# A change to a kernel

A Trainium2 kernel in raw Bass. Each change is traced through the code before it is run; then its result is given, and at the end why.

## The inputs

From the reference program:

~~~python
kernel_name = 'mk_macaron_d1_jaxref_r8_1d2403'
_drawn_inputs = setup_inputs
def setup_inputs(seed: int=0):
    np.random.seed(seed)
    _w = jnp.asarray
    def _L0_attn_setup():
        import jax, jax.numpy as jnp
        import numpy as np
        FP32_EPS = 1.1920929e-07
        def rms_norm(x):
            return x * jax.lax.rsqrt(jnp.mean(x * x, axis=-1, keepdims=True) + FP32_EPS)
        key = jax.random.key(seed)
        k1, k2, k3, k4 = jax.random.split(key, 4)
        n_embd, n_qkv = (128, 128)
        B, T = (4, 1024)
        def casted_init(k, out_f, in_f):
            s = 3.0 ** 0.5 * in_f ** (-0.5)
            return jax.random.uniform(k, (out_f, in_f), jnp.float32, -s, s)
        return {'x': jax.random.normal(k1, (B, T, n_embd), jnp.float32), 'w_qkv': casted_init(k2, 3 * n_qkv, n_embd), 'w_swiglu': casted_init(k3, 2 * n_embd, n_qkv), 'w_out': casted_init(k4, n_embd, n_embd)}
    _L0_attn_in = _L0_attn_setup()
    def _L0_ffn_setup():
        import jax, jax.numpy as jnp
        import numpy as np
        B, S, D, F, E, NS, K = (2, 128, 128, 512, 8, 8, 2)
        FS = F // NS
        key = jax.random.key(seed)
        ks = jax.random.split(key, 8)
        scale = 0.02
        return {'hidden_states': jax.random.normal(ks[0], (B, S, D), jnp.float32), 'gate_W': jax.random.normal(ks[1], (E, D), jnp.float32) * scale, 'w1_e': jax.random.normal(ks[2], (E, D, F), jnp.float32) * scale, 'w3_e': jax.random.normal(ks[3], (E, D, F), jnp.float32) * scale, 'w2_e': jax.random.normal(ks[4], (E, F, D), jnp.float32) * scale, 'w1_s': jax.random.normal(ks[5], (NS, D, FS), jnp.float32) * scale, 'w3_s': jax.random.normal(ks[6], (NS, D, FS), jnp.float32) * scale, 'w2_s': jax.random.normal(ks[7], (NS, FS, D), jnp.float32) * scale}
    _L0_ffn_in = _L0_ffn_setup()
    _d = {'L0_attn_x': _L0_attn_in['x'], 'L0_attn_w_qkv': _L0_attn_in['w_qkv'], 'L0_attn_w_swiglu': _L0_attn_in['w_swiglu'], 'L0_attn_w_out': _L0_attn_in['w_out'], 'L0_ffn_gate_W': _L0_ffn_in['gate_W'], 'L0_ffn_w1_e': _L0_ffn_in['w1_e'], 'L0_ffn_w3_e': _L0_ffn_in['w3_e'], 'L0_ffn_w2_e': _L0_ffn_in['w2_e'], 'L0_ffn_w1_s': _L0_ffn_in['w1_s'], 'L0_ffn_w3_s': _L0_ffn_in['w3_s'], 'L0_ffn_w2_s': _L0_ffn_in['w2_s']}
    _x0 = _d['L0_attn_x']
    _d['L0_attn_x'] = jax.random.normal(jax.random.fold_in(jax.random.key(seed), 1), (16, 256, 128), dtype=_x0.dtype)
    del _x0
    return _d
def setup_inputs(seed=0):
    import zlib
    import numpy as np
    out = dict(_drawn_inputs(seed))
    spreads = {}
    factors = {'L0_attn_w_qkv': 5.879,
     'L0_attn_w_swiglu': 5.195,
     'L0_attn_w_out': 5.105,
     'L0_ffn_gate_W': 8.0,
     'L0_ffn_w1_e': 8.0,
     'L0_ffn_w3_e': 8.0,
     'L0_ffn_w2_e': 8.0,
     'L0_ffn_w1_s': 8.0,
     'L0_ffn_w3_s': 8.0,
     'L0_ffn_w2_s': 8.0}
    for name, (base, spread) in spreads.items():
        noise = np.random.default_rng([zlib.crc32(name.encode()), seed]).standard_normal(out[name].shape)
        drawn = base * np.exp(spread * noise) if base else spread * noise
        out[name] = jnp.asarray(drawn.astype(out[name].dtype))
    for name, factor in factors.items():
        out[name] = (out[name] * factor).astype(out[name].dtype)
    return out
~~~

## The kernel

This version passes the check below. Parts that the changes do not touch are left out, as marked.

~~~python
import concourse.bass as bass
from concourse import mybir
from contextlib import ExitStack
P = 128
D = 128
NT = 4096
TILES = NT // P
E = 8
TOPK = 2
F = 512
FT = F // P
CH = 4
CHUNKS = TILES // CH
SEQ = 256
BATCHES = NT // SEQ
TB = SEQ // P
PT = 2
PAIR = PT * P
PAIRS = TOPK * NT // PAIR + E - 1
RUN = PT * PAIRS
TILES_R = RUN
GT = 4
GROUPS = -(-RUN // GT)
LAST = RUN - GT * (GROUPS - 1)
RING = 3
SEND_LAG = RING + 2
BATCH = 4
DEEP = 4
BATCHES_P = TOPK * TILES // BATCH
ROW = D + TOPK
LN_EPS = 1e-5
# ... lines 32 to 39 stand in the diff
TAKEN = [sum(e.values()) for e in EARLY]
RANK_STEP = [5, 3]
# ... lines 42 to 48 stand in the diff
SUM_STEP = {31: 0, 33: 1, 34: 2}
SUM_LAG = 1
POOL_STAGES = [("qkv_rsqrt", 5), ("residual", 5), ("at_rsqrt", 3), ("mean_square", 4), ("add_routed", 1)]
DVE_STAGES = [("at_normalise", 4), ("at_aggregate", 3), ("gate_g", 8), ("at_statistics", 2), ("gate_u", 8),
              ("invert", 6), ("scale_q", 6), ("weigh_v", 5), ("attend", 6), ("add_attention", 9)]
# ... lines 54 to 86 left out
def pipelined(eng, stages, count, unroll, guard=2, at=None, straight=False):
    deepest = max(d for _, d in stages)
    head = count if straight else -(-(deepest + guard) // unroll) * unroll
    def static(k):
        if at and k in at:
            at[k]()
        for stage, d in stages:
            i = k - d
            if 0 <= i < count:
                stage(Step.of(i, unroll))
    for k in range(min(head, count)):
        static(k)
    if count > head:
        with eng.Fori(0, (count - head) // unroll) as r:
            for u in range(unroll):
                for stage, d in stages:
                    k = head + u - d
                    stage(Step(r + k // unroll, k % unroll, unroll, k))
    for k in range(count, count + deepest):
        static(k)
class Chain:
    def __init__(self, eng, sem):
        self.eng, self.sem, self.n = eng, sem, 0
# ... lines 110 to 113 left out
def macaron(nc, x, w_qkvT, w_swigluT, w_outT, gateT, w1_e, w3_e, w2_e, w1_s, w3_s, w2_s, out):
    ctx = ExitStack()
    with ctx:
        def sb(name, shape, dt=fp32):
            return ctx.enter_context(nc.sbuf_tensor(name, shape, dt))
        def ps(name, shape, dt=fp32):
            return ctx.enter_context(nc.psum_tensor(name, shape, dt))
        def sem(name):
            return ctx.enter_context(nc.semaphore(name))
        tokens = nc.dram_tensor("tokens", [NT, ROW], fp32, kind="Internal").ap()
        results = nc.dram_tensor("results", [(TOPK * TILES + TILES_R) * P, D], fp32, kind="Internal").ap()
        def overlaid(*groups):
            handles = {}
            for group in groups[:-1]:
                with ExitStack() as lent:
                    for name, shape, dt in group:
                        handles[name] = lent.enter_context(nc.sbuf_tensor(name, shape, dt))
            for name, shape, dt in groups[-1]:
# ... lines 132 to 141 stand in the diff
        W13S, W13SL = memory["W13S"], memory["W13SL"]
        W2S = sb("W2S", [P, FT, D])
        GATE = sb("GATE", [P, P])
        WQKV = sb("WQKV", [P, 3 * D])
        WSW = sb("WSW", [P, 2 * D])
# ... lines 147 to 150 left out
        before = sb("before", [P, P], bf16)
        ones16 = sb("ones16", [P, P], bf16)
        rev_e = sb("rev_e", [P, E])
        not_first = sb("not_first", [P, E, TILES])
        pair_no = sb("pair_no", [P, PAIRS])
# ... lines 156 to 164 left out
        row_a = sb("row_a", [P, TILES])
        row_b = sb("row_b", [P, TILES])
        second = sb("second", [P, TILES])
        second_exp = sb("second_exp", [P, TILES])
        chosen_rows = sb("chosen_rows", [P, E], bf16)
        pair_bits = sb("pair_bits", [P, 2, E], i32)
        npair = sb("npair", [P, E])
        tend = sb("tend", [P, E])
        tstart = sb("tstart", [P, E])
        base = sb("base", [P, E])
        pair_e = sb("pair_e", [P, PAIRS])
        w_off = sb("w_off", [P, PAIRS], i32)
        posf = sb("posf", [P, TOPK, TILES])
        pos = sb("pos", [P, TOPK, TILES], i32)
        pos_bits = sb("pos_bits", [P, 2, TOPK, TILES], i32)
        pos_part = sb("pos_part", [P, 2, TOPK * TILES])
        is_choice = sb("is_choice", [P, TOPK, TILES_R])
        gate_parts = sb("gate_parts", [P, 2, GT, TOPK])
        gate = sb("gate", [P, RING, GT])
# ... lines 184 to 195 left out
        memory = overlaid(
            [("xTH", [P, 2, GT, P], fp32r), ("xTL", [P, 2, GT, P], fp32r)],
            [(name, [P, TILES, E], fp32) for name in ("logit", "prob", "cand", "onehot0", "onehot1", "pick")] +
            [(name, [P, E, TILES], fp32) for name in ("chosen", "cum")] +
            [("pair_cmp", [P, PAIRS, E], fp32)])
        xTH = memory["xTH"]
# ... lines 202 to 205 left out
        onehot = [memory[f"onehot{k}"] for k in range(TOPK)]
# ... lines 207 to 210 left out
        memory = overlaid(
            [("hT", [P, 2, FT, PAIR], fp32),
             ("yout", [P, 2, GT, D], fp32)],
            [("XN", [P, TILES, ROW], fp32)])
        hT = memory["hT"]
        yout = memory["yout"]
        XN = memory["XN"]
        memory = overlaid(
            [("Y", [P, 4, TOPK, TB, D], fp32), ("XNT", [P, NT], fp32)],
            [("hs", [P, 2, FT, CH * P], fp32),
             ("at_place", [P, DEEP, BATCH, P], bf16),
             ("in_tile", [P, DEEP, BATCH, TILES_R], bf16),
             ("pair", [P, DEEP, BATCH, 2, TILES_R], bf16),
             ("silu", [P, 2, F], fp32)])
        Y = memory["Y"]
        XNT = memory["XNT"]
        hs = memory["hs"]
        silu = memory["silu"]
        at_place = memory["at_place"]
        in_tile = memory["in_tile"]
        pair = memory["pair"]
        memory = overlaid(
            [("xn", [P, 2, TB, D], fp32),
# ... lines 234 to 237 left out
             ("den", [P, 2, TB, D], fp32),
             ("rec", [P, 2, TB, D], fp32),
             ("ysc", [P, 2, TB, D], fp32),
             ("ya", [P, 2, TB, D], fp32),
             ("yT", [P, 2, TB * P], fp32),
# ... lines 243 to 255 stand in the diff
        sq = memory["sq"]
        wkv = memory["wkv"]
        tq = memory["tq"]
        den = memory["den"]
        rec = memory["rec"]
        ysc = memory["ysc"]
        ya = memory["ya"]
        yT = memory["yT"]
        tg = memory["tg"]
        ag = memory["ag"]
        ha = memory["ha"]
# ... lines 267 to 274 stand in the diff
        psT = ps("psT", [P, 512])
        psY = ps("psY", [P, 512])
        x_in = [sem(f"x_in{c}") for c in range(CHUNKS)]
        small_in = sem("small_in")
        experts_in = sem("experts_in")
# ... lines 280 to 288 stand in the diff
        ln_stat = sem("ln_stat")
        ln_scaled = sem("ln_scaled")
        xn_done = sem("xn_done")
        xnT_psum = sem("xnT_psum")
        xnT_done = sem("xnT_done")
# ... lines 294 to 304 left out
        w_off_done = sem("w_off_done")
# ... lines 306 to 308 left out
        place_made = sem("place_made")
# ... lines 310 to 313 left out
        u_full = sem("u_full")
        silu_done = sem("silu_done")
        h_done = sem("h_done")
        sh_full = sem("sh_full")
        sh_added = sem("sh_added")
# ... lines 319 to 325 stand in the diff
        y_psum = sem("y_psum")
        y_done = sem("y_done")
        y_part = sem("y_part")
        y_sent = [sem(f"y_sent{p}") for p in range(2)]
        y_in = [sem(f"y_in{p}") for p in range(4)]
# ... lines 331 to 367 left out
        last_y = [psY, psT]
        block = ctx.enter_context(nc.Block())
        CONSTS = 13
        SHARED = CHUNKS * FT
        front = [chunks * FT for chunks in FRONT]
        def shared_at(l, k):
            return l * (SHARED + RUN) + (k if k < front[l] else RUN + k)
        first_routed = [l * (SHARED + RUN) + front[l] for l in range(2)]
        def fetched(l, g):
            turn = l * GROUPS + g
            short = sum(1 for n in range(turn % RING, turn + 1, RING) if n % GROUPS == GROUPS - 1)
            return 16 * (GT * (turn // RING + 1) - (GT - LAST) * short)
        def slot(l, g):
            return (l * GROUPS + g) % RING
        def sent(l, par, groups):
            whole = l * GROUPS // 2 + groups
            short = 0 if par != (GROUPS - 1) % 2 else l + (1 if groups == GROUPS // 2 else 0)
# ... lines 385 to 396 left out
        results_v = results[0:TOPK * NT, :].rearrange("(k p i) d -> p k i d", k=TOPK, p=P)
        @block.sync
        def _(sp):
# ... lines 400 to 405 left out
            for dst, src in ((W13[:, 0, :], w1_e), (W13[:, 1, :], w3_e), (W2[:, :], w2_e)):
                sp.dma_start(dst, src).then_inc(experts_in, 16)
            for dst, src in ((WQKV[:, :], w_qkvT), (WSW[:, :], w_swigluT), (WOUT[:, :], w_outT)):
                sp.dma_start(dst, src).then_inc(attn_in, 16)
            for l in range(2):
                def keep_tokens(s):
                    sp.wait_ge(gates_done, l + 1)
                    sp.wait_ge(xn_done, s.i + (l * CHUNKS + 1))
                    chunk = bass.ds(s.i * CH, CH)
                    sp.dma_start(tokens_v[:, chunk, :], XN[:, chunk, :]).then_inc(tokens_out, 16)
                pipelined(sp, [(keep_tokens, 0)], CHUNKS, 2)
                for p in range(2):
                    sp.wait_ge(y_sent[p], sent(l, p, GROUPS // 2))
                if l == 1:
                    for c in range(CHUNKS):
                        chunk = slice(c * CH, (c + 1) * CH)
                        for k in range(TOPK):
                            sp.dma_start(YF[:, k, chunk, :], results_v[:, k, chunk, :]).then_inc(yf_in[c], 16)
# ... lines 424 to 435 left out
                def load_results(s):
                    if s.past(4):
                        sp.wait_ge(routed_added, s.i - 3)
                    for k in range(TOPK):
                        sp.dma_start(Y[:, s.u % 4, k, :, :], results_v[:, k, bass.ds(s.i * TB, TB), :])\
                          .then_inc(y_in[s.u % 4], 16)
                pipelined(sp, [(load_results, 0)], BATCHES, 4, straight=True)
        @block.gpsimd
        def _(pool):
# ... lines 445 to 461 left out
            pool.iota(own_row[:, :], pattern=[[P, TILES_R]], base=TOPK * NT + 1, channel_multiplier=1,
# ... lines 463 to 467 left out
            pool.iota(rev_e[:, :], pattern=[[-1, E]], base=E, channel_multiplier=0,
                      allow_small_or_imprecise_dtypes=True).then_inc(consts, 1)
            pool.iota(pair_no[:, :], pattern=[[1, PAIRS]], base=0, channel_multiplier=0,
# ... lines 471 to 476 left out
            def add_routed(s):
                xs = X[:, bass.ds(s.i * TB, TB), :]
                pool.wait_ge(y_in[s.u % 4], 16 * TOPK * (s.over(4) + 1))
                if s.first == 0:
                    pool.wait_ge(sh_added, FRONT[0])
                if s.first == FRONT[0] * CH // TB:
                    pool.wait_ge(sh_added, CHUNKS)
                pool.tensor_tensor(xs, xs, Y[:, s.u % 4, 0, :, :], ALU.add).then_inc(add_link, 1)
                wait_apart(pool, add_link, s.i + 1)
                pool.tensor_tensor(xs, xs, Y[:, s.u % 4, 1, :, :], ALU.add).then_inc(routed_added, 1)
            for l in range(2):
                def low_xnT(s):
                    wait_apart(pool, xnT_high, s.i + (l * CHUNKS + 1))
                    chunk = bass.ds(s.i * CH * P, CH * P)
                    pool.tensor_tensor(XNTL[:, chunk], XNT[:, chunk], XNTH[:, chunk].bitcast(fp32), ALU.subtract)\
                        .then_inc(xnT_split, 1)
                def low_shared():
                    pool.wait_ge(ws_high, 1)
                    pool.tensor_tensor(W13SL[:, :, :], W13S[:, :, :], W13SH[:, :, :].bitcast(fp32), ALU.subtract)\
                        .then_inc(ws_split, 1)
                for c in range(CHUNKS + LOW_LAG[l]):
                    if c < CHUNKS and (l == 0 or c >= POOL_AHEAD):
                        scale_ln(l, Step.of(c, 2))
                    if l == 0 and c == 3:
# ... lines 501 to 513 stand in the diff
                def fetch_row(g, t):
                    if t == 0 and g >= RING:
                        pool.wait_ge(xT_done, GROUPS * l + g - RING + 1)
                    tile = g * GT + t
                    pool.indirect_dma_start(
                        rows[:, slot(l, g), t, :], None, tokens,
                        bass.IndirectOffsetOnAxis(ap=source[:, tile:tile + 1], axis=0))\
                        .then_inc(rows_in[slot(l, g)], 16)
                def send_result(g, t):
                    last = g == GROUPS - 1
                    if last and t == 0:
                        pool.wait_ge(y_sent[g % 2], sent(l, g % 2, GROUPS // 2 - 1))
                    if last and t < LAST - 1:
                        pool.wait_ge(y_part, (LAST - 1) * l + t + 1)
                    elif last or t == 0:
                        pool.wait_ge(y_done, GROUPS * l + g + 1)
                    tile = g * GT + t
                    pool.indirect_dma_start(
                        results, bass.IndirectOffsetOnAxis(ap=target[:, tile:tile + 1], axis=0),
                        yout[:, g % 2, t, :], None).then_inc(y_sent[g % 2], 16)
                for g in range(GROUPS + SEND_LAG):
                    for t in range(GT):
                        if g * GT + t < RUN:
                            fetch_row(g, t)
                        if 0 <= (g - SEND_LAG) * GT + t < RUN:
# ... lines 539 to 556 left out
                def residual(s):
                    wait_apart(pool, xn_ready, s.i + 1)
                    xs = X[:, bass.ds(s.i * TB, TB), :]
# ... lines 560 to 571 left out
                if l == 0:
# ... lines 573 to 579 left out
                    pipelined(pool, [(stages[n], d) for n, d in POOL_STAGES], BATCHES, 4, straight=True,
                              at={k: scale_ahead(chunks) for k, chunks in LN_STEPS.items() if k < POOL_END})
        @block.vector
        def _(dve):
# ... lines 584 to 587 left out
            TE = [P, TILES, E]
            ET = [P, E, TILES]
# ... lines 590 to 605 left out
            def normalise(l, s):
                dve.wait_ge(ln_scaled, s.i + (l * CHUNKS + 1))
                for t in range(CH):
                    i = dve.tensor_scalar(XN[:, s.i * CH + t, 0:D], X[:, s.i * CH + t, :],
                                          ln_mv[:, s.u % 2, t, 0:1], ln_rstd[:, s.u % 2, t:t + 1],
                                          ALU.subtract, ALU.mult)
                i.then_inc(xn_done, 1)
            for l in range(2):
                def gated(hidden, s, turn):
                    dve.wait_ge(silu_done, turn + 1)
                    dve.wait_ge(u_full, turn + 1)
                    dve.tensor_tensor(hidden, silu[:, s.u % 2, :], psU[:, s.u % 2, :], ALU.mult).then_inc(h_done, 1)
                def gated_shared(s):
# ... lines 619 to 622 left out
                    gated(hs[:, s.u // FT, s.u % FT, :], s, shared_at(l, s.i))
                def add_shared(c):
                    dve.wait_ge(sh_full, c + (CHUNKS * l + 1))
                    xs = X[:, c * CH:(c + 1) * CH, :].rearrange("p t d -> p (t d)")
                    dve.scalar_tensor_tensor(xs, psH[:, c % 2, :], 0.25 / NS, xs, ALU.mult, ALU.add)\
                       .then_inc(sh_added, 1)
                done = [0]
                def shared_steps(n):
                    for _ in range(n):
                        k = done[0]
                        done[0] += 1
                        if k < front[l]:
                            gated_shared(Step.of(k, 2 * FT))
                        if k >= 6 and k % FT == 6 % FT and k // FT <= FRONT[l]:
                            add_shared(k // FT - 1)
# ... lines 638 to 654 left out
                dve.tensor_tensor(cand[:, :, :], logit[:, :, :], wide(row_a[:, :], TE), ALU.subtract)\
# ... lines 656 to 663 left out
                route.then(dve.tensor_tensor(logit[:, :, :], logit[:, :, :], wide(second[:, :], TE), ALU.subtract))
# ... lines 665 to 677 left out
                def slots_of():
                    flat = "p e i -> p (e i)"
                    dve.wait_ge(ranked, l + 1)
                    route.then(dve.tensor_scalar(pair_bits[:, 0, :], psY[:, E:2 * E], float(PAIR - 1), None, ALU.add))
# ... lines 682 to 684 left out
                    route.then(dve.tensor_tensor_scan(tend[:, :], ones[:, 0:E], npair[:, :], 0.0,
                                                      ALU.mult, ALU.add))
                    route.then(dve.tensor_tensor(tstart[:, :], tend[:, :], npair[:, :], ALU.subtract))
                    dve.scalar_tensor_tensor(base[:, :], tstart[:, :], float(PAIR), psY[:, 0:E], ALU.mult, ALU.add)\
# ... lines 689 to 692 left out
                    route.then(dve.tensor_tensor_scan(cum[:, :, :].rearrange(flat), not_first[:, :, :].rearrange(flat),
                                                      chosen[:, :, :].rearrange(flat), 0.0,
                                                      ALU.mult, ALU.add))
                    shared_steps(1)
                    for k in range(TOPK):
# ... lines 698 to 706 left out
                def batch(b):
# ... lines 708 to 710 left out
                    if b >= DEEP:
                        dve.wait_ge(pair_made, BATCHES_P * l + b - DEEP + 1)
                        dve.wait_ge(batch_used, BATCHES_P * l + b - DEEP + 1)
# ... lines 714 to 719 left out
                    i.then_inc(place_made, 1)
                def experts():
                    cmp3 = [P, PAIRS, E]
# ... lines 723 to 725 left out
                    dve.tensor_scalar(w_off[:, :], pair_e[:, :], float(E - 1), float(F),
                                      ALU.min, ALU.mult).then_inc(w_off_done, 1)
                def table():
                    dve.wait_ge(batch_used, BATCHES_P * (l + 1))
                    place, rest = psT[:, 0:TILES_R], psT[:, TILES_R:2 * TILES_R]
# ... lines 731 to 734 left out
                    route.then(dve.scalar_tensor_tensor(spare, spare, float(TILES), rest, ALU.mult, ALU.add))
                    route.then(dve.tensor_scalar(other, found[:, :], float(NT + P) - 0.5, None, ALU.is_ge))
                    route.then(dve.scalar_tensor_tensor(spare, other, float(NT - TILES), spare, ALU.mult, ALU.add))
# ... lines 738 to 743 left out
                    dve.scalar_tensor_tensor(source[:, :], other, float(-NT), found[:, :], ALU.mult, ALU.add)\
# ... lines 745 to 747 left out
                def copy_xT(s):
                    if s.u % GT:
                        return
                    g, par = s.over(GT), s.u // GT
                    dve.wait_ge(xT_psum, g + (GROUPS * l + 1))
                    dve.wait_ge(choices_made, l + 1)
                    n = min(GT, RUN - g * GT)
                    dve.tensor_tensor(gate_parts[:, par, 0:n, :], rows[:, slot(l, g), 0:n, D:ROW],
# ... lines 756 to 770 stand in the diff
                        shared_steps(1)
                    for _ in range(PLAN[l].get(k, 0)):
                        batch(taken)
                        taken += 1
                    if k == TABLE_STEP[l]:
                        table()
                        experts()
                def gated_routed(s):
                    turn = s.i + first_routed[l]
                    dve.wait_ge(silu_done, turn + 1)
                    dve.wait_ge(u_full, turn + 1)
# ... lines 782 to 787 stand in the diff
                def copy_y_last(par, t):
                    dve.wait_ge(y_psum, RUN * (l + 1) - LAST + t + 1)
                    if t == 0:
                        dve.wait_ge(y_sent[par], sent(l, par, GROUPS // 2 - 1))
                    return dve.tensor_scalar(yout[:, par, t, :], last_y[t % 2][:, t * D:(t + 1) * D],
                                             gate[:, (GROUPS - 1) % RING, t:t + 1], None, ALU.mult)
                def copy_y(s):
                    if s.i >= RUN - LAST:
                        copy_y_last(s.u // GT, s.u % GT).then_inc(y_done if s.i == RUN - 1 else y_part, 1)
                        return
                    if s.u % GT != GT - 1:
                        return
                    g, par = s.over(GT), s.u // GT
                    dve.wait_ge(y_psum, s.i + (RUN * l + 1))
                    if s.past(2 * GT):
# ... lines 803 to 809 stand in the diff
                    added = [0]
                    def add_half():
                        c, k = halves[added[0]]
                        if k == 0:
                            dve.wait_ge(yf_in[c], 16 * TOPK)
                        elif k > 0:
                            dve.wait_ge(last_link, (added[0] + 1) // 2)
                        if c >= FRONT[1] and (k == TOPK - 1 or c < CHUNKS - 1):
# ... lines 818 to 820 left out
                        i = dve.tensor_tensor(xs, xs, YF[:, k, c * CH:(c + 1) * CH, :], ALU.add)
                        i.then_inc(last_link if k < TOPK - 1 else last_added, 1)
# ... lines 823 to 827 left out
                    for k in range(front[1], SHARED):
                        gated_shared(Step.of(k, 2 * FT))
                        if k % FT == 6 % FT and k // FT > FRONT[1]:
                            add_shared(k // FT - 1)
# ... lines 832 to 838 left out
                            add_sums(SUM_STEP[k - SUM_LAG])
                    add_half()
                    dve.wait_ge(last_link, len(DVE_CHUNKS))
                    add_shared(CHUNKS - 1)
                    add_half()
# ... lines 844 to 849 stand in the diff
                    for t in range(TB):
                        i = dve.bn_stats(at_stats[:, s.u, t, :],
                                         X[:, bass.ds(s.i * TB + t, 1), :].rearrange("p a d -> p (a d)"))
                    i.then_inc(at_link, 1)
                def at_aggregate(s):
# ... lines 855 to 865 left out
                def at_normalise(s):
# ... lines 867 to 870 left out
                    for t in range(TB):
                        xt = X[:, bass.ds(s.i * TB + t, 1), :].rearrange("p a d -> p (a d)")
                        i = dve.tensor_scalar(xn[:, s.u, t, :], xt, at_mv[:, s.u, t, 0:1],
                                              at_rstd[:, s.u, t:t + 1], ALU.subtract, ALU.mult)
# ... lines 875 to 906 left out
                def add_attention(s):
                    dve.wait_ge(at_psum, s.i + 1)
                    dve.wait_ge(xres_done, s.i + 1)
                    xs = X[:, bass.ds(s.i * TB, TB), :].rearrange("p t d -> p (t d)")
# ... lines 911 to 922 left out
                pipelined(dve, [(stages[n], d) for n, d in DVE_STAGES], BATCHES, 2, straight=True,
                          at={k: ln_ahead(chunks) for k, chunks in LN_STEPS.items()})
        @block.scalar
        def _(act):
            act.wait_ge(consts, CONSTS)
            for l in range(2):
                def copy_xnT(s):
                    act.wait_ge(xnT_psum, s.i + (CHUNKS * l + 1))
                    act.activation(XNT[:, bass.ds(s.i * CH * P, CH * P)], psH[:, s.u, :], ACT.Copy)\
                       .then_inc(xnT_done, 1)
                def copy_logits(s):
                    act.wait_ge(logits_done, s.i + (CHUNKS * l + 1))
                    act.activation(logit[:, bass.ds(s.i * CH, CH), :],
                                   psY[:, :].rearrange("p (t e) -> p t e", t=CH)[:, :, 0:E], ACT.Copy)\
                       .then_inc(logits_out, 1)
                def high_xnT(s):
                    act.wait_ge(logits_done, s.i + (CHUNKS * l + 1))
                    chunk = bass.ds(s.i * CH * P, CH * P)
                    act.activation(XNTH[:, chunk], XNT[:, chunk], ACT.Copy).then_inc(xnT_high, 1)
                if l == 0:
                    act.wait_ge(small_in, 64)
                    act.activation(W13SH[:, :, :], W13S[:, :, :], ACT.Copy).then_inc(ws_high, 1)
# ... lines 945 to 949 left out
                def silu_shared(k):
                    silu_of(Step.of(k, 2), shared_at(l, k))
                def pairs(b):
                    act.wait_ge(tile_made, BATCHES_P * l + b + 1)
                    if b >= DEEP:
                        act.wait_ge(batch_used, BATCHES_P * l + b - DEEP + 1)
                    act.activation(pair[:, b % DEEP, :, 0, :], in_tile[:, b % DEEP, :, :], ACT.Copy,
                                   scale=partition[:, 0:1])
                    for m in range(BATCH):
                        i = act.activation(pair[:, b % DEEP, m, 1, :], in_tile[:, b % DEEP, m, :], ACT.Copy,
                                           scale=float(b * BATCH + m + 1))
                    i.then_inc(pair_made, 1)
                taken = 0
                if l == 0:
                    for c in range(CHUNKS + 2):
# ... lines 965 to 970 left out
                        for _ in range(EARLY[l].get(c, 0)):
                            silu_shared(taken)
                            taken += 1
                    silu_shared(taken)
                else:
                    high = 0
                    for c in range(TURNED, CHUNKS + 1):
# ... lines 978 to 982 left out
                        high_xnT(Step.of(high, 2))
                        high += 1
                    silu_shared(taken)
                    for c in range(high, CHUNKS):
                        high_xnT(Step.of(c, 2))
                act.wait_ge(second_found, l + 1)
# ... lines 989 to 1031 stand in the diff
                    continue
                def copy_anT(s):
                    act.wait_ge(anT_psum, s.i + 1)
                    if s.past(2):
                        act.wait_ge(qkv_psum, s.i - 1)
                    act.activation(anT[:, s.u % 2, :], psT[:, 0:TB * P], ACT.Copy).then_inc(anT_done, 1)
# ... lines 1038 to 1057 left out
                def denominator(s):
# ... lines 1059 to 1062 left out
                    act.activation(den[:, s.u % 2, :, :], sums[:, :, 0, :], ACT.Copy, scale=2.0, bias=2e-6)\
                       .then_inc(den_done, 1)
                def copy_yT(s):
# ... lines 1066 to 1068 left out
                    act.activation(yT[:, s.u % 2, :], psT[:, TB * P:2 * TB * P], ACT.Copy).then_inc(yT_done, 1)
# ... lines 1070 to 1074 left out
                def copy_turned(c):
                    act.wait_ge(xnT_psum, CHUNKS + c + 1)
                    act.activation(XNT[:, c * CH * P:(c + 1) * CH * P], psG[:, c % 2, :], ACT.Copy).then_inc(xnT_done, 1)
                def copy_scores(c):
                    act.wait_ge(logits_done, CHUNKS + c + 1)
                    act.activation(logit[:, c * CH:(c + 1) * CH, :],
                                   psH[:, c % 2, :].rearrange("p (t e) -> p t e", t=CH)[:, :, 0:E], ACT.Copy)\
# ... lines 1082 to 1090 left out
                pipelined(act, [(stages[n], d) for n, d in ACT_STAGES], BATCHES, 4, straight=True,
# ... lines 1092 to 1095 left out
        def _(pe):
# ... lines 1097 to 1102 left out
            entries = {}
            def table_entry(l, s):
                key = (l, s.i // PT)
                if key not in entries:
                    entries[key] = pe.value_load(w_off[0:1, s.i // PT:s.i // PT + 1], min_val=0, max_val=(E - 1) * F)
                return entries[key]
            for l in range(2):
                def in_shared(s):
# ... lines 1111 to 1115 left out
                    chunk = bass.ds(s.over(FT) * CH * P, CH * P)
                    tile = slice(f * P, (f + 1) * P)
                    turn = shared_at(l, s.i)
# ... lines 1119 to 1124 left out
                    product(psU[:, s.u % 2, :], W13SH[:, 1, tile], W13SL[:, 1, tile], XNTH[:, chunk], XNTL[:, chunk])\
                        .then_inc(u_full, 1)
                taken = 0
                if l == 1:
                    pe.wait_ge(at_added, BATCHES)
                for c in range(TURNED if l else 0, CHUNKS + 1):
# ... lines 1131 to 1139 left out
                    if c > (SCORED if l else 0):
# ... lines 1141 to 1143 left out
                        for t in range(CH):
                            tok = ((c - 1) * CH + t) * P
                            i = pe.matmul(psY[:, t * P:(t + 1) * P], XNT[:, tok:tok + P], GATE[:, :],
                                          start=True, stop=True)
                        i.then_inc(logits_done, 1)
                    for _ in range(EARLY[l].get(c, 0)):
                        in_shared(Step.of(taken, 2 * FT))
                        taken += 1
                def out_shared(s):
                    if s.u % FT:
                        return
                    c, par = s.over(FT), s.u // FT
                    pe.wait_ge(h_done, shared_at(l, s.i) + FT)
                    if s.past(2 * FT):
                        pe.wait_ge(sh_added, c + (CHUNKS * l - 1))
                    for t in range(CH):
                        for f in range(FT):
                            i = pe.matmul(psH[:, par, t * D:(t + 1) * D], hs[:, par, f, t * P:(t + 1) * P],
                                          W2S[:, f, :], start=(f == 0), stop=(f == FT - 1))
                    i.then_inc(sh_full, 1)
                def rank():
                    pe.wait_ge(picked, l + 1)
                    pe.matmul(psY[:, 0:E], before[:, :], chosen_rows[:, :], start=True, stop=True)
                    pe.matmul(psY[:, E:2 * E], ones16[:, :], chosen_rows[:, :], start=True, stop=True)\
                      .then_inc(ranked, 1)
                def batch(b):
                    pe.wait_ge(place_made, BATCHES_P * l + b + 1)
                    pe.wait_ge(pair_made, BATCHES_P * l + b + 1)
                    for m in range(BATCH):
                        i = pe.matmul(psT[:, 0:2 * TILES_R], at_place[:, b % DEEP, m, :],
                                      pair[:, b % DEEP, m, :, :].rearrange("p a j -> p (a j)"),
                                      start=(b + m == 0), stop=(b == BATCHES_P - 1 and m == BATCH - 1))
                    i.then_inc(batch_used, 1)
                def transpose_rows(s):
                    if s.u % GT:
                        return
                    g, par = s.over(GT), s.u // GT
                    pe.wait_ge(rows_in[slot(l, g)], fetched(l, g))
                    for t in range(min(GT, RUN - g * GT)):
                        i = pe.transpose(psT[:, t * P:(t + 1) * P], rows[:, slot(l, g), t, 0:D], ident[:, :])
                    i.then_inc(xT_psum, 1)
                batches = 0
                for k in range(taken, SHARED + 1):
# ... lines 1187 to 1189 left out
                    if k < front[l]:
                        in_shared(Step.of(k, 2 * FT))
                    if k == front[l] + 1:
                        transpose_rows(Step.of(0, 2 * GT))
                    if 5 <= k < front[l] + 5:
                        out_shared(Step.of(k - 5, 2 * FT))
                    if k == RANK_STEP[l]:
# ... lines 1197 to 1203 stand in the diff
                    flat = "p t c -> p (t c)"
                    tokens_of = bass.ds(s.u % GT // PT * PT, PT)
                    high, low = xTH[:, par, tokens_of, :].rearrange(flat), xTL[:, par, tokens_of, :].rearrange(flat)
# ... lines 1207 to 1213 stand in the diff
                            f = s.u % PT * (FT // PT) + j
                            cols, n = slice(f * P, (f + 1) * P), s.u // PT % 2
                            i = product(out[:, s.u % 2, j * PAIR:(j + 1) * PAIR], w_high[n][:, w, cols],
                                        w_low[n][:, w, cols], high, low)
                        i.then_inc(full, 1)
# ... lines 1219 to 1221 left out
                def out_routed(s):
                    at = table_entry(l, s)
                    if s.u % PT == 0:
                        pe.wait_ge(h_done, s.i + (first_routed[l] + PT))
                    if s.u % GT == 0 and s.past(GT):
                        pe.wait_ge(y_done, s.over(GT) + GROUPS * l)
                    t = s.u % GT
                    into = last_y[t % 2] if s.i >= RUN - LAST else psY
                    for f in range(FT):
                        i = pe.matmul(into[:, t * D:(t + 1) * D], hT[:, s.u // PT % 2, f, s.u % PT * P:(s.u % PT + 1) * P],
                                      W2[:, bass.ds(at + f * D, D)], start=(f == 0), stop=(f == FT - 1))
                    i.then_inc(y_psum, 1)
                def look_up(s):
                    if s.u % PT == 0:
                        for f in range(FT):
                            pe.lower_ap(W2[:, bass.ds(table_entry(l, s) + f * D, D)])
                pipelined(pe, [(in_routed, 4), (look_up, 5), (out_routed, 6), (transpose_later, 0)], RUN, 2 * GT,
                          straight=True)
                def sum_results(n):
                    pe.wait_ge(yf_in[PE_CHUNKS[n]], 16 * TOPK)
                    if n == 0:
                        pe.wait_ge(y_done, 2 * GROUPS)
# ... lines 1244 to 1246 left out
                    for k in range(TOPK):
                        i = pe.matmul(last_y[n % 2][:, :], ident[:, :],
                                      YF[:, k, chunk, :].rearrange("p t d -> p (t d)"),
                                      start=(k == 0), stop=(k == TOPK - 1))
                    i.then_inc(last_summed, 1)
                for k in range(front[l], SHARED + 3):
                    if k < SHARED:
                        in_shared(Step.of(k, 2 * FT))
                    if k >= front[l] + 5:
# ... lines 1256 to 1265 left out
                def transpose_xn(s):
# ... lines 1267 to 1272 left out
                    for t in range(TB):
                        i = pe.transpose(psT[:, t * P:(t + 1) * P], xn[:, s.u, t, :], ident[:, :])
# ... lines 1275 to 1283 left out
                def cumulate(s):
# ... lines 1285 to 1287 left out
                    part = [wkv[:, s.u, t, :, :].rearrange("p a d -> p (a d)") for t in range(TB)]
                    pe.matmul(psU[:, 0, 0:256], upto[:, :], part[0], start=True, stop=True)
                    pe.matmul(psU[:, 0, 256:512], ones[:, :], part[0], start=True, stop=False)
                    pe.matmul(psU[:, 0, 256:512], upto[:, :], part[1], start=False, stop=True)\
                      .then_inc(cum_psum, 1)
                def transpose_y(s):
# ... lines 1294 to 1300 left out
                    for t in range(TB):
                        i = pe.transpose(psT[:, (TB + t) * P:(TB + t + 1) * P], ya[:, s.u, t, :], ident[:, :])
# ... lines 1303 to 1329 left out
                def score_chunk(c):
# ... lines 1331 to 1334 left out
                    for t in range(CH):
                        tok = (c * CH + t) * P
                        i = pe.matmul(psH[:, c % 2, t * P:(t + 1) * P], XNT[:, tok:tok + P], GATE[:, :],
# ... lines 1338 to 1346 left out
                pipelined(pe, [(stages[n], d) for n, d in PE_STAGES], BATCHES, 2, straight=True,
                          at={k: ahead(k) for k in TURNED_STEP})
_INS = ["x", "w_qkvT", "w_swigluT", "w_outT", "gateT", "w1_e", "w3_e", "w2_e", "w1_s", "w3_s", "w2_s"]
def kernel(L0_attn_x, L0_attn_w_qkv, L0_attn_w_swiglu, L0_attn_w_out, L0_ffn_gate_W, L0_ffn_w1_e,
# ... lines 1351 to 1358 left out
    gateT[:, :E] = np.asarray(L0_ffn_gate_W).T
    w1, w3, w2 = (np.asarray(a) for a in (L0_ffn_w1_e, L0_ffn_w3_e, L0_ffn_w2_e))
    arrays = {
        "x": lay(x.reshape(NT, D)),
# ... lines 1363 to 1366 left out
        "w1_e": lay(w1.transpose(1, 0, 2).reshape(D, E * F)),
        "w3_e": lay(w3.transpose(1, 0, 2).reshape(D, E * F)),
        "w2_e": lay(w2.reshape(E, FT, P, D).transpose(2, 0, 1, 3).reshape(P, E * FT * D)),
        "w1_s": lay(np.asarray(L0_ffn_w1_s).transpose(1, 0, 2).reshape(D, F)),
        "w3_s": lay(np.asarray(L0_ffn_w3_s).transpose(1, 0, 2).reshape(D, F)),
        "w2_s": lay(np.asarray(L0_ffn_w2_s).reshape(F, D)),
# ... lines 1373 to 1375 left out
    out = nc.dram_tensor("out", [NT, D], fp32, kind="ExternalOutput").ap()
# ... lines 1377 to 1379 left out
~~~

## The check

Each version is built for the chip and then run in the instruction-level simulator with its race detector on. The run must end, and the outputs must be finite and agree with the reference within bounds. A version can fail by a data race, a semaphore race, a deadlock, NaN or inf, wrong values, a read of memory that it has not written, or a refusal by the build. The simulator fills memory that was never written with NaN and refuses most reads of bytes that still belong to an earlier tile.

## Change 1, to the kernel above

~~~diff
--- before.py
+++ after.py
@@ -32,8 +32,6 @@
 LEAST = -3.0e38
 RMS_EPS = 1.1920929e-07
 NS = 8
-WCOLS = 1024
-WPARTS = E * F // WCOLS
 EARLY = ({c: 1 for c in range(5, CHUNKS + 1)}, {})
 EARLY_LAG = 2
 LOW_LAG = (4, CHUNKS)
@@ -42,7 +40,7 @@
 PLAN = [{n + 4 + step: 2 - step % 2 if step < 10 else 1 for step in range(11)} for n in TAKEN]
 PLAN_LAG = 3
 TABLE_STEP = [n + 15 for n in TAKEN]
-FRONT = [7, 6]
+FRONT = [6, 5]
 PE_CHUNKS = (0, 2, 4)
 DVE_CHUNKS = tuple(c for c in range(CHUNKS) if c not in PE_CHUNKS)
 HALF_STEP = 28
@@ -132,10 +130,12 @@
                 handles[name] = sb(name, shape, dt)
             return handles
         X = sb("X", [P, TILES, D])
-        W13H = sb("W13H", [P, 2, E * F], fp32r)
-        memory = overlaid([("W13", [P, 2, E * F], fp32)], [("YF", [P, TOPK, TILES, D], fp32)],
-                          [("W13L", [P, 2, E * F], fp32r)])
-        W13, W13L, YF = memory["W13"], memory["W13L"], memory["YF"]
+        W13 = sb("W13", [P, 2, E * F])
+        memory = overlaid([(f"w_{part}{n}", [P, 2, F], fp32r) for n in range(2) for part in ("high", "low")],
+                          [("YF", [P, TOPK, TILES, D], fp32)])
+        w_high = [memory[f"w_high{n}"] for n in range(2)]
+        w_low = [memory[f"w_low{n}"] for n in range(2)]
+        YF = memory["YF"]
         W2 = sb("W2", [P, E * FT * D])
         W13SH = sb("W13SH", [P, 2, F], fp32r)
         memory = overlaid([("W13S", [P, 2, F], fp32)], [("W13SL", [P, 2, F], fp32r)])
@@ -243,13 +243,7 @@
              ("tg", [P, 2, TB * P], fp32),
              ("ag", [P, 2, TB * P], fp32),
              ("ha", [P, 2, TB * P], fp32)],
-            [("rows", [P, RING, GT, ROW], fp32),
-             ("gap", [P, 4 * CH * P - RING * GT * ROW], fp32),
-             ("w_low1", [P, 2, F], fp32r),
-             ("last_chunks", [P, (CHUNKS - 6) * CH * P], fp32),
-             ("w_high0", [P, 2, F], fp32r),
-             ("w_low0", [P, 2, F], fp32r),
-             ("w_high1", [P, 2, F], fp32r)],
+            [("rows", [P, RING, GT, ROW], fp32)],
             [("XNTL", [P, NT], fp32r), ("XNTH", [P, NT], fp32r)])
         xn = memory["xn"]
         anT = memory["anT"]
@@ -267,8 +261,6 @@
         XNTH = memory["XNTH"]
         XNTL = memory["XNTL"]
         rows = memory["rows"]
-        w_high = [memory[f"w_high{n}"] for n in range(2)]
-        w_low = [memory[f"w_low{n}"] for n in range(2)]
         psG = ps("psG", [P, 2, 512])
         psU = ps("psU", [P, 2, 512])
         psH = ps("psH", [P, 2, 512])
@@ -280,9 +272,8 @@
         attn_in = sem("attn_in")
         ws_high = sem("ws_high")
         ws_split = sem("ws_split")
-        high_made = sem("high_made")
-        w_split = sem("w_split")
-        pair_weights = sem("pair_weights")
+        pair_high = sem("pair_high")
+        pair_split = sem("pair_split")
         consts = sem("consts")
         const_link = sem("const_link")
         ln_link = sem("ln_link")
@@ -319,7 +310,7 @@
         rows_in = [sem(f"rows_in{p}") for p in range(RING)]
         xT_psum = sem("xT_psum")
         xT_done = sem("xT_done")
-        xT_link = sem("xT_link")
+        xT_high = sem("xT_high")
         table_link = sem("table_link")
         choices_made = sem("choices_made")
         gate_link = sem("gate_link")
@@ -501,13 +492,6 @@
                         low_shared()
                     if c >= LOW_LAG[l]:
                         low_xnT(Step.of(c - LOW_LAG[l], 2))
-                if l == 0:
-                    pool.wait_ge(place_made, BATCHES_P)
-                    for j in range(2 * WPARTS):
-                        w, cols = j % 2, bass.ds(j // 2 * WCOLS, WCOLS)
-                        pool.wait_ge(high_made, j + 1)
-                        pool.tensor_tensor(W13L[:, w, cols], W13[:, w, cols],
-                                           W13H[:, w, cols].bitcast(fp32), ALU.subtract).then_inc(w_split, 1)
                 pool.wait_ge(tokens_out, 16 * CHUNKS * (l + 1))
                 pool.wait_ge(table_done, l + 1)
                 pool.wait_ge(u_full, shared_at(l, RING * FT - 1) + 1)
@@ -756,15 +740,27 @@
                                       is_choice[:, :, g * GT:g * GT + n].rearrange("p a t -> p t a"),
                                       ALU.mult).then_inc(gate_link, 1)
                     flat = "p t c -> p (t c)"
-                    dve.tensor_copy(xTH[:, par, :, :].rearrange(flat), psT[:, :]).then_inc(xT_link, 1)
                     dve.wait_ge(gate_link, g + (GROUPS * l + 1))
                     dve.tensor_reduce(gate[:, g % RING, 0:n], gate_parts[:, par, 0:n, :], X_AXIS, ALU.add)
-                    dve.wait_ge(xT_link, g + (GROUPS * l + 1))
+                    dve.wait_ge(xT_high, g + (GROUPS * l + 1))
                     dve.tensor_tensor(xTL[:, par, :, :].rearrange(flat), psT[:, :],
                                       xTH[:, par, :, :].rearrange(flat).bitcast(fp32), ALU.subtract)\
                        .then_inc(xT_done, 1)
+                entries = {}
+                def low_weights(p):
+                    if p >= PAIRS:
+                        return
+                    if p == 0:
+                        dve.wait_ge(w_off_done, l + 1)
+                    dve.wait_ge(pair_high, PAIRS * l + p + 1)
+                    entries[p] = dve.value_load(w_off[0:1, p:p + 1], min_val=0, max_val=(E - 1) * F)
+                    dve.tensor_tensor(w_low[p % 2][:, :, :], W13[:, :, bass.ds(entries[p], F)],
+                                      w_high[p % 2][:, :, :].bitcast(fp32), ALU.subtract).then_inc(pair_split, 1)
                 taken = 0
                 for k in range(SHARED):
+                    if k == front[l]:
+                        low_weights(0)
+                        low_weights(1)
                     if k == front[l] + 6 % FT:
                         copy_xT(Step.of(0, 2 * GT))
                     if k == done[0]:
@@ -782,6 +778,9 @@
                     half = bass.ds(s.u % PT * (FT // PT), FT // PT)
                     dve.tensor_tensor(hT[:, s.u // PT % 2, half, :].rearrange("p f c -> p (f c)"), silu[:, s.u % 2, :],
                                       psU[:, s.u % 2, :], ALU.mult).then_inc(h_done, 1)
+                def low_later(s):
+                    if s.i % PT == PT - 1:
+                        low_weights(s.i // PT + PT)
                 def copy_xT_later(s):
                     if s.i > 0:
                         copy_xT(s)
@@ -803,7 +802,7 @@
                         dve.wait_ge(y_sent[par], sent(l, par, s.over(2 * GT)))
                     dve.tensor_tensor(yout[:, par, :, :], psY[:, :].rearrange("p (t d) -> p t d", t=GT),
                                       wide(gate[:, g % RING, :], [P, GT, D]), ALU.mult).then_inc(y_done, 1)
-                pipelined(dve, [(gated_routed, 4), (copy_y, 6), (copy_xT_later, 0)], RUN, 2 * GT,
+                pipelined(dve, [(gated_routed, 4), (copy_y, 6), (low_later, 4), (copy_xT_later, 0)], RUN, 2 * GT,
                           straight=True)
                 if l == 1:
                     halves = [(c, k) for c in DVE_CHUNKS for k in range(TOPK)]
@@ -844,6 +843,8 @@
                     continue
                 for k in range(front[0], SHARED):
                     gated_shared(Step.of(k, 2 * FT))
+                    if k % FT == 6 % FT and k // FT > FRONT[0]:
+                        add_shared(k // FT - 1)
                 add_shared(CHUNKS - 1)
                 def at_statistics(s):
                     dve.wait_ge(routed_added, s.i + 1)
@@ -989,43 +990,39 @@
                 act.wait_ge(shifted, l + 1)
                 act.activation(prob[:, :, :], cand[:, :, :], ACT.Exp)
                 act.activation(second_exp[:, :], second[:, :], ACT.Exp).then_inc(expd, 1)
-                if l == 0:
-                    act.wait_ge(experts_in, 48)
+                def high_xT(g):
+                    act.wait_ge(xT_psum, GROUPS * l + g + 1)
+                    act.activation(xTH[:, g % 2, :, :].rearrange("p t c -> p (t c)"), psT[:, :], ACT.Copy)\
+                       .then_inc(xT_high, 1)
+                entries = {}
+                def high_weights(p):
+                    if p >= PAIRS:
+                        return
+                    if p >= PT:
+                        act.wait_ge(u_full, first_routed[l] + PT * (p - 1))
+                    entries[p] = act.value_load(w_off[0:1, p:p + 1], min_val=0, max_val=(E - 1) * F)
+                    act.activation(w_high[p % 2][:, :, :], W13[:, :, bass.ds(entries[p], F)], ACT.Copy)\
+                       .then_inc(pair_high, 1)
                 batches = 0
                 for k in range(taken + 1, SHARED):
                     if k < front[l]:
                         silu_shared(k)
-                    part = k - taken - 1
-                    if l == 0 and part < 2 * WPARTS:
-                        cols = bass.ds(part // 2 * WCOLS, WCOLS)
-                        act.activation(W13H[:, part % 2, cols], W13[:, part % 2, cols], ACT.Copy).then_inc(high_made, 1)
+                    if k == front[l] + 1:
+                        high_xT(0)
+                    if k == min(TABLE_STEP[l] + 3, front[l] - 1):
+                        act.wait_ge(w_off_done, l + 1)
+                        act.wait_ge(experts_in, 48)
+                        for p in range(PT):
+                            high_weights(p)
                     for _ in range(PLAN[l].get(k - 1, 0)):
                         pairs(batches)
                         batches += 1
-                def weights_of(p, part):
-                    if p >= PAIRS:
-                        return
-                    if part == 0 and p < PT:
-                        act.wait_ge(u_full, shared_at(l, (4 + 2 * p) * FT - 1) + 1)
-                    elif part == 0:
-                        act.wait_ge(u_full, first_routed[l] + PT * (p - 1))
-                    if p not in entries:
-                        entries[p] = act.value_load(w_off[0:1, p:p + 1], min_val=0, max_val=(E - 1) * F)
-                    kept, used = ((W13H, w_high), (W13L, w_low))[part]
-                    act.activation(used[p % 2][:, :, :], kept[:, :, bass.ds(entries[p], F)], ACT.Copy)\
-                       .then_inc(pair_weights, 1)
-                entries = {}
-                act.wait_ge(w_off_done, l + 1)
-                act.wait_ge(w_split, 2 * WPARTS)
-                for p in range(PT):
-                    weights_of(p, 0)
-                    weights_of(p, 1)
                 for k in range(RUN):
                     silu_of(Step.of(k, 2), first_routed[l] + k)
-                    if k % PT == 1:
-                        weights_of(k // PT + PT, 0)
-                    elif k > 0:
-                        weights_of(k // PT - 1 + PT, 1)
+                    if k % GT == 0 and k // GT + 1 < GROUPS:
+                        high_xT(k // GT + 1)
+                    if k % PT == PT - 1:
+                        high_weights(k // PT + PT)
                 for k in range(front[l], SHARED):
                     silu_shared(k)
                 if l == 1:
@@ -1197,7 +1194,6 @@
                         rank()
                 pe.wait_ge(w_off_done, l + 1)
                 pe.wait_ge(experts_in, 48)
-                pe.wait_ge(w_split, 2 * WPARTS)
                 pe.wait_ge(ranks_read, l + 1)
                 def in_routed(s):
                     par, turn = s.u // GT, s.i + first_routed[l]
@@ -1207,7 +1203,7 @@
                     if s.u % GT == 0:
                         pe.wait_ge(xT_done, s.over(GT) + (GROUPS * l + 1))
                     if s.u % PT == 0:
-                        pe.wait_ge(pair_weights, PT * (PAIRS * l + s.i // PT + 1))
+                        pe.wait_ge(pair_split, PAIRS * l + s.i // PT + 1)
                     for out, w, used, full in ((psG, 0, silu_done, g_full), (psU, 1, h_done, u_full)):
                         pe.wait_ge(used, turn - 1)
                         for j in range(FT // PT):
~~~

### Trace

1. The hunks in order.
 - WCOLS and WPARTS go. FRONT becomes [6, 5], so `front` is [24, 20].
 - W13H and W13L go. W13 stands alone; w_high0/1 and w_low0/1 now overlay YF.
 - The rows group shrinks to `rows`.
 - Semaphores pair_high, pair_split and xT_high replace high_made, w_split, pair_weights and xT_link.
 - Pool loses the W13L subtraction.
 - DVE: copy_xT no longer writes xTH; low_weights is added, with stage low_later; layer 0's tail gets add_shared.
 - ACT gets high_xT and high_weights. PE drops w_split and waits for pair_split.

2. Space. Before: W13H 2·4096·4 = 32768 B plus a 32768 B overlay. After: W13 32768 B plus an overlay ending in YF, 2·32·128·4 = 32768 B. The lent group is 4·2·512·4 = 16384 B and fits under YF. The rows group stays under XNTL+XNTH at 32768 B. The total is unchanged.

3. Is w_high/w_low safe against YF? YF is loaded only at l = 1, after `sp.wait_ge(y_sent[p], sent(l, p, GROUPS // 2))`. The last sends follow y_done, which follows every routed matmul, and those follow the splits. W13 is no longer overwritten, so layer 1 can read it again. Ordered.

4. Weight pairs. PAIRS = 39, RUN = 78, GROUPS = 20, LAST = 2. High weights 0 and 1 come at ACT k = min(22, 23) = 22 in layer 0 and min(18, 19) = 18 in layer 1, behind w_off_done and experts_in 48. Pair 2 is made at k = 1 after `u_full >= first_routed + 2`, when tiles 0 and 1 have finished reading slot 0. Pair 21 at k = 39 waits for 40, so pair 19 is done. Pair 38 at k = 73 waits for 74, so pair 36 is done; p = 39 returns.
 DVE waits for pair_high p+1 before writing w_low, and so inherits ACT's u_full wait. PE waits for pair_split p+1. ACT cannot overwrite w_high while DVE still reads it: the old pair's matmuls waited for that split. In layer 1, pairs 0 and 1 come after ACT passed layer 0's trailing silus, whose matmuls follow all the routed ones. No uncovered reuse appears.

5. Operands. DVE reads W13 and w_high from SBUF, both starting at partition 0, and writes fp32r as the old xTL subtraction did. ACT reads a register-offset slice of W13, as it did of W13H. high_xT reads PSUM on ACT, which the Trainium skill's PSUM page allows for any dtype. DVE's value_load follows its w_off_done wait.

6. xTH and psT. ACT writes xTH[g%2] behind xT_psum; DVE reads psT only after xT_high, so the two engines are not in the bank together. The PSUM page makes even two colliding reads an error, so this wait carries weight. xT_done follows both reads, and in_routed waits for it.
 Reuse: at k = 4g ACT has passed silu of tile 4g, so tiles 4g-4..4g-1 are complete before group g+1 overwrites group g-1's slot; the tensor engine page states that matmuls complete in program order. xTH lies over logit, prob, cand and onehot0. The first xT_psum needs fetched rows, which need tokens_out and table_done, hence the finished routing. The last group reads psT's older upper columns, which were written. Closed.

7. Can the start deadlock? DVE's table at k = 19 (layer 0) needs the last batch_used, issued by PE at k = 21. PE's in_shared(21) and out_shared(16) need h_done 20, met by DVE's gated step 19. ACT's pairs end at k = 19, before it blocks at 22. DVE at k = 24 needs pair_high, already available. ACT's high_xT(0) at 25 meets PE's transpose at 25, and DVE's copy_xT at 26 follows. Layer 1 has table 15, last batch 17, weights 18, then 20, 21, 22: the same order.

8. Steady loop. At PE step 4g+4, in_routed(4g) precedes the transpose of group g+1; ACT has silu 4g behind it and waits only for that transpose. out_routed(4g-2) needs gated(4g-1) at DVE step 4g+3, before any wait on group g+1. low_later(4g-1) waits for ACT's high_weights(2g+1) at k = 4g-1, which needs only u_full of a tile DVE has already seen. ACT's final k = 72 makes group 19; 76 makes none. No cycle.

9. FRONT in layer 0. The front loop does out_shared for chunks 0..5, and DVE adds 0..5 by k = 26. The tail runs k = 24..31: the new line adds chunk 6 at k = 30, then add_shared(7). add_routed waits for 6, then at batch 12 (tile 24, chunk 6) for 8. In layer 1 the front adds 0..4 and the tail adds 5 at 26 and 6 at 30. HALF_STEP is 28, so chunk 5 is added by then; PE_CHUNKS 0, 2, 4 lie below 5. Counts agree.

10. Does the extra trailing chunk touch lent memory? Y takes 4·2·2·128·4 = 8192 B at the head of the overlay that hs shares; hs half 0 is 4·512·4 = 8192 B. Chunk 6 uses half 0 (k = 24..27), now after the routed run. load_results can write Y once y_sent is full, and its printed waits name no shared-expert semaphore. Lines 424 to 435, directly before it, are left out and may hold such a wait. Printed lines alone do not order Y's DMA against hs chunk 6; whether SP waits there cannot be read.

11. rows spans 6240 B, reaching 96 B into XNTL chunk 3 (from 6144). table_done follows the last PE batch, at k = 21 or 17, after in_shared 15, so chunk 3 was read. Removing Pool's place_made wait loses nothing, since table_done implies it.

12. Weighing. The new weight and xT handshakes close on every printed wait, and the tail counts agree. The riskiest access is the Y load over hs half 0, and its deciding lines are unseen; if nothing there waits, a data race would come first. The rest is consistent throughout, down to the tail's new add_shared, so the forecast leans to a pass with that race as the main alternative.

Verdict before the run: it passes the check (chance of passing: 60 in 100).

### Result

The version failed with a data race.

~~~text
RaceCondition: Single-core race (core 0)
WRITE(Y) without proper synchronization with prior op WRITE(hs) which is DVE instruction #460, but this WRITE is only synchronized with DVE instructions through #459. The current op is SDMA packets on HWDGE queue of SP (qSPDynamicHW) engines 0,1,2,3,4,5,6,7,8,9,10,11,12,13,14,15 (#26 on engine 0).
Prior Instruction I-3149 : DVE TensorTensor wait:S[u_full]>=103 out=[dt.float32@hs_set:[[4096, 128], [1, 512]]] in=[dt.float32@silu_set:[[1024, 128], [1, 512]], dt.float32@psU_set:[[1024, 128], [1, 512]]] op=AluOpType.mult  update:S[h_done]++1
Current Instruction I-123 :  SP DMACopy wait:S[y_sent1]>=608 out=[dt.float32@Y_set:[[2048, 128], [1, 256]]] in=[dt.float32@results_set:[[4096, 128], [1, 256]]] queue=qSPDynamicHW mode=Copy oob_is_err=True cce_op=AluOpType.bypass single_packet=False ant_dge_precooked=True  update:S[y_in0]+=16
~~~

## Trying a fix

Step 10 found it. The prior write waits for `u_full` 103, turn 102, so it is `gated_shared(24)`, chunk 6 in `hs` half 0. SP's `Y` load waits only for `y_sent1` 608. SP needs `sh_added` at `CHUNKS - 1`, which also covers the chunk's `hs` reads.

~~~diff
--- before.py
+++ after.py
@@ -431,4 +431,5 @@
                         sp.dma_start(Y[:, s.u % 4, k, :, :], results_v[:, k, bass.ds(s.i * TB, TB), :])\
                           .then_inc(y_in[s.u % 4], 16)
+                sp.wait_ge(sh_added, CHUNKS - 1)
                 pipelined(sp, [(load_results, 0)], BATCHES, 4, straight=True)
         @block.gpsimd
~~~

The seventh `sh_added` follows `sh_full` for chunk 6, hence its four `hs` writes and all PE reads. Chunk 7 uses half 1, beyond `Y`'s 8192 B. DVE reaches that increment without any routed result being added, so the new wait forms no printed cycle. Counts and space stay unchanged. The main risk is a second fault in layer 1, whose tail now starts at chunk 5 and has left-out lines. Chance of passing: 84 in 100.

The patched version passed the check.

The run confirms that one wait for the seventh `sh_added` cures the race; the patched version was not run on a chip. It orders somewhat more than the shared bytes need: the seventh `sh_added` comes at DVE step k = 30, so the first `Y` loads also wait for chunk 6's addition to `X` and for `gated_shared(28)` to `gated_shared(30)`, which write the other half. By the printed code, `sh_full` at `CHUNKS - 1` would cover the same `hs` writes and reads without those; it was not run.

"waits only for `y_sent1` 608" holds of the wait on the reported instruction alone: the printed loop makes SP wait for both `y_sent` semaphores, and later loads for `routed_added`.

## Why change 1 failed

The deciding rule, from message and code, is that two accesses to shared bytes, at least one of them a write, by an engine and a DMA that nothing else orders need a semaphore path. With FRONT 7, the tail held only chunk 7 (k = 28 to 31), in the hs half outside Y; that protected the passing kernel. A chip could be harmed too (not run): by the Trainium skill's architecture page, engines synchronize only through semaphores, so hs or Y may be overwritten before its reader.

The trace in hindsight. Step 10 found the very pair: "Printed lines alone do not order Y's DMA against hs chunk 6; whether SP waits there cannot be read." Step 12 then let a possible unseen wait outweigh that and "leans to a pass".

What was not checked is where the old tail wrote. With `FRONT = [7, 6]` only k = 28 to 31 remained in layer 0, `s.u // FT` = 1, beyond Y's 8192 B. The earlier kernel therefore needed no wait between Y and the tail, so its passing gave no ground to expect one. The change adds none on SP, and the printed waits, y_sent and routed_added, do not cover `gated_shared(24)` before the first loads. Those lines supported a forecast of a race; the omitted lines themselves are no fault of the trace.

The patched version passed with the rest of the change in place, so the check found no second fault behind the race.

To carry over. When a constant moves loop trips past a phase boundary, compute which buffer half the moved trips write and compare its bytes with whatever overlays it in the later phase. If the old trips fell outside those bytes, the existing waits need not cover the new ones.
